# A change to a kernel

A Trainium2 kernel in raw Bass. Each change is traced through the code before it is run; then its result is given, and at the end why.

## The inputs

From the reference program:

~~~python
kernel_name = 'mk_gnn_resnorm_d4_gnn_r32_e3b3e5'
~~~

The reference program's inputs, by name, type and shape:

~~~text
x: float32 [3125, 64]
src: int32 [103125]
dst: int32 [103125]
edge_type_8: int32 [103125]
node_vec1: float32 [3125, 1]
L0_gnn_W1_out: float32 [64, 64]
L0_gnn_W1_back: float32 [64, 64]
L0_gnn_W2_out: float32 [64, 64]
L0_gnn_W2_back: float32 [64, 64]
L1_gnn_W1: float32 [128, 128]
L1_gnn_b1: float32 [128]
L1_gnn_W2: float32 [128, 64]
L1_gnn_b2: float32 [64]
L2_gnn_l1_wq: float32 [64, 128]
L2_gnn_l1_bq: float32 [128]
L2_gnn_l1_wk: float32 [64, 128]
L2_gnn_l1_bk: float32 [128]
L2_gnn_l1_wv: float32 [64, 128]
L2_gnn_l1_bv: float32 [128]
L2_gnn_l1_ws: float32 [64, 64]
L2_gnn_l1_bs: float32 [64]
L2_gnn_l2_wq: float32 [64, 128]
L2_gnn_l2_bq: float32 [128]
L2_gnn_l2_wk: float32 [64, 128]
L2_gnn_l2_bk: float32 [128]
L2_gnn_l2_wv: float32 [64, 128]
L2_gnn_l2_bv: float32 [128]
L2_gnn_l2_ws: float32 [64, 64]
L2_gnn_l2_bs: float32 [64]
L3_gnn_weight: float32 [2, 8, 64, 64]
L3_gnn_root: float32 [2, 64, 64]
L3_gnn_bias: float32 [2, 64]
~~~

## The kernel

This version passes the check below. Parts that the changes do not touch are left out, as marked.

~~~python
import concourse.bass as bass
from concourse import mybir
from concourse.alu_op_type import AluOpType as ALU
from contextlib import ExitStack, contextmanager
import itertools
F32 = mybir.dt.float32
I32 = mybir.dt.int32
I16 = mybir.dt.int16
F16 = mybir.dt.float16
BF16 = mybir.dt.bfloat16
U16 = mybir.dt.uint16
ACT = mybir.ActivationFunctionType
AX = mybir.AxisListType
ds = bass.ds
P = 128
N = 3125
E = 103125
# ... lines 18 to 20 left out
NP = W * P
TAIL = N - (W - 1) * P
T = -(-E // P)
CH = -(-T // P)
NT = CH * P
FULL_T = E // P
LAST_T = E - FULL_T * P
CN = 16
HC = 3 * D + 2
NO_NODE = 4000.0
CUT = 512
# ... lines 32 to 39 left out
NEG = -1e30
_serial = itertools.count()
class Own:
    def __init__(self, eng, sem):
        self.eng, self.sem, self.base, self.n = eng, sem, 0, 0
    def at(self, base):
        self.base, self.n = base, 0
# ... lines 47 to 49 left out
    def wait(self):
        self.eng.wait_ge(self.sem, self.base + self.n)
# ... lines 52 to 54 left out
def wait_alone(eng, sem, value, passed):
    eng.wait_ge(sem, value)
    eng.sem_inc(passed, 1)
# ... lines 58 to 60 left out
    def sem(self, name):
        self.sems.append(self.nc.alloc_semaphore(name))
        return self.sems[-1]
# ... lines 64 to 68 left out
def allocate(nc, ctx):
    k = Kept(nc)
    def sb(name, shape, dt):
        return ctx.enter_context(nc.sbuf_tensor(name, shape, dt))
# ... lines 73 to 76 left out
    k.src_t = sb("src_t", [P, NT], F32)
    k.dst_t = sb("dst_t", [P, NT], F32)
    k.msg_row = sb("msg_row", [P, NT], I32)
    k.typ = sb("typ", [P, NT], F32)
# ... lines 81 to 92 left out
    k.cnt_windows = NP // CN
    k.cnt_fixed = 4
    k.cnt_row = sb("cnt_row", [1, k.cnt_windows, 4], I32)
    k.cnt_spans = nc.dram_tensor("count_spans", [k.cnt_windows, 4], I32).ap()
    k.rounds = nc.dram_tensor("neighbour_rounds", [W, 4], I32).ap()
    k.rounds_row = sb("rounds_row", [1, W, 4], I32)
    k.ways = nc.dram_tensor("neighbour_ways", [1, 4], I32).ap()
    k.at = nc.dram_tensor("count_rows", [W, P, NP], BF16).ap()
    k.a = nc.dram_tensor("count_panels", [W, P, W, P], BF16).ap()
    k.packed = nc.dram_tensor("type_panels", [W, P, W, P], U16).ap()
# ... lines 103 to 108 stand in the diff
    k.agg = sb("agg", [P, W, 2, D], F32)
    k.parts = sb("parts", [P, W, 2, HC], BF16)
def allocate_edges(nc, ctx, k):
    sb = lambda n, s, d: ctx.enter_context(nc.sbuf_tensor(n, s, d))
    k.p = sb("p", [P, W, 2 * D], F32)
def allocate_attention(nc, ctx, k):
    sb = lambda n, s, d: ctx.enter_context(nc.sbuf_tensor(n, s, d))
    k.qt = sb("qt", [P, NP], F32)
    k.kt = sb("kt", [P, NP], F32)
    k.va = sb("va", [P, W, 2 * D], F32)
def allocate_relations(nc, ctx, k):
    sb = lambda n, s, d: ctx.enter_context(nc.sbuf_tensor(n, s, d))
    k.hp = sb("hp", [P, W, NREL, HC], BF16)
def prepare(nc, k, x, src, dst, edge_type, node_vec1):
    with ExitStack() as ctx:
        sb = lambda n, s, d: ctx.enter_context(nc.sbuf_tensor(n, s, d))
        sem = lambda n: k.sem(n)
# ... lines 126 to 128 left out
        rowf = sb("rowf", [P, NT], F32)
        tp = [ctx.enter_context(nc.psum_tensor(f"tp{j}", [P, 2 * CUT], F32)) for j in range(3)]
        blank, loaded, consts, floats, turned, kept = map(
            sem, ("blank", "loaded", "consts", "floats", "turned", "kept"))
        own_v, own_p = map(sem, ("prep_own", "prep_own_p"))
# ... lines 134 to 138 left out
        def _(sp):
# ... lines 140 to 150 left out
            sp.dma_start(k.vec[:, 0:W - 1],
                         node_vec1[0:(W - 1) * P, :].rearrange("(w p) a -> p (w a)", p=P),
                         allow_slow_non_contiguous=True).then_inc(loaded, 16)
            sp.dma_start(k.vec[0:TAIL, W - 1:W], node_vec1[(W - 1) * P:N, :]).then_inc(loaded, 16)
        @block.gpsimd
        def _(pool):
# ... lines 157 to 163 left out
            own.did(pool.memset(k.identb[:, :], 0.0))
            own.did(pool.memset(k.tri[:, :], 1.0))
            own.wait()
            for m in (k.ident, k.identb):
                pool.affine_select(out=m[:, :], in_=m[:, :], compare_op=ALU.not_equal, fill=1.0, base=0,
                                   pattern=[[-1, P]], channel_multiplier=1).then_inc(consts, 1)
            pool.affine_select(out=k.tri[:, :], in_=k.tri[:, :], compare_op=ALU.is_gt, fill=0.0, base=0,
                               pattern=[[1, P]], channel_multiplier=-1).then_inc(consts, 1)
            pool.iota(k.iota_p[:, :], pattern=[[1, P]], base=0, channel_multiplier=0,
# ... lines 173 to 178 stand in the diff
            v.wait_ge(loaded, 16 * 13)
            for j in range(3):
                v.tensor_copy(rawf[j][:, :, :], raw[j][:, :, :]).then_inc(floats, 1)
            v.wait_ge(floats, 2)
            v.tensor_reduce(t_min[:, :], rawf[1][:, :, :], AX.X, ALU.min)
            v.tensor_reduce(t_max[:, :], rawf[1][:, :, :], AX.X, ALU.max)
            for j, out in enumerate((k.src_t, k.dst_t, k.typ)):
                v.wait_ge(turned, j + 1)
                v.tensor_copy(out[:, :], tp[j][:, 0:NT]).then_inc(kept, 1)
            v.wait_ge(kept, 3)
            own.do(v.scalar_tensor_tensor(rowf[:, :], k.typ[:, :], float(NP), k.src_t[:, :], ALU.mult, ALU.add))
# ... lines 190 to 198 left out
def span_tables(nc, k, name, nodes, least, fixed, table, row_out):
    with ExitStack() as ctx:
        sb = lambda n, s, d: ctx.enter_context(nc.sbuf_tensor(f"{name}_{n}", s, d))
        sem = lambda n: k.sem(f"{name}_{n}")
        count = k.cnt_windows // 2
        lo = sb("lo", [count, 2], F32)
        hi = sb("hi", [count, 2], F32)
        hit = sb("hit", [count, 2, NT], F32)
        far = sb("far", [count, 2, NT], F32)
        place = sb("place", [count, NT], F32)
        ones = sb("ones", [count, count], F32)
        bound = sb("bound", [count, 4, 2], F32)
        row = sb("row", [count, 2, 4], I32)
        bc = [ctx.enter_context(nc.psum_tensor(f"{name}_bc{j}", [count, 2 * CUT], F32)) for j in range(2)]
        before_ps = ctx.enter_context(nc.psum_tensor(f"{name}_before", [count, CUT], F32))
        consts, spread, own_v, counted, before, tabled, stored = map(
            sem, ("consts", "spread", "own", "counted", "before", "tabled", "stored"))
        block = ctx.enter_context(nc.Block())
        @block.gpsimd
        def _(pool):
            pool.iota(lo[:, :], pattern=[[count * nodes, 2]], base=0, channel_multiplier=nodes,
                      allow_small_or_imprecise_dtypes=True).then_inc(consts, 1)
            pool.iota(hi[:, :], pattern=[[count * nodes, 2]], base=nodes - 1, channel_multiplier=nodes,
                      allow_small_or_imprecise_dtypes=True).then_inc(consts, 1)
# ... lines 223 to 228 stand in the diff
                for c in range(CH):
                    last = pe.matmul(bc[j][:, c * P:(c + 1) * P], t[:, c:c + 1].broadcast_to([P, count]),
                                     k.ident[:, :], start=True, stop=True, skip_group_check=True)
                last.then_inc(spread, 1)
            pe.wait_ge(counted, 1)
            pe.matmul(before_ps[:, 0:1], k.tri[0:count, 0:count], bound[:, 2, 0:1], start=True, stop=True)
            pe.matmul(before_ps[:, 1:2], ones[:, :], bound[:, 2, 0:1], start=True, stop=False)
            pe.matmul(before_ps[:, 1:2], k.tri[0:count, 0:count], bound[:, 2, 1:2], start=False,
                      stop=True).then_inc(before, 1)
        @block.vector
        def _(v):
            own = Own(v, own_v)
            v.wait_ge(consts, 4)
            v.wait_ge(spread, 2)
            for j in range(2):
                own.did(v.tensor_scalar(far[:, j, :], bc[0][:, 0:NT], lo[:, j:j + 1], None, ALU.is_ge))
            own.wait()
            for j in range(2):
                own.did(v.scalar_tensor_tensor(hit[:, j, :], bc[1][:, 0:NT], hi[:, j:j + 1], far[:, j, :],
                                               ALU.is_le, ALU.mult))
            own.wait()
            for j in range(2):
                own.did(v.scalar_tensor_tensor(far[:, j, :], place[:, :], 1.0, hit[:, j, :], ALU.add, ALU.mult))
            own.wait()
            own.did(v.tensor_reduce(bound[:, 1, :], far[:, :, :], AX.X, ALU.max))
            for j in range(2):
                own.did(v.scalar_tensor_tensor(hit[:, j, :], place[:, :], -float(NT), hit[:, j, :], ALU.add, ALU.mult))
# ... lines 256 to 268 left out
            v.wait_ge(before, 1)
# ... lines 270 to 272 left out
        def _(sp):
            sp.wait_ge(tabled, 1)
            sp.dma_start(table.rearrange("(j p) c -> p j c", j=2), row[:, :, :]).then_inc(stored, 16)
            sp.wait_ge(stored, 16)
            sp.dma_start(row_out[:, :, :], table.rearrange("(a w) c -> a w c", a=1)).then_inc(stored, 16)
            sp.wait_ge(stored, 32)
def load_row(eng, row, bounds):
    regs = [eng.alloc_register(f"row_{next(_serial)}") for _ in bounds]
    eng.load(regs, row)
    out = []
    for reg, (lo, hi) in zip(regs, bounds):
        kept = eng.alloc_register(f"row_{next(_serial)}")
        eng.reg_alu(kept, reg, lo, ALU.max)
        out.append(eng.snap(kept, min_val=lo, max_val=hi))
    return out
def count_edges(nc, k):
    with ExitStack() as ctx:
        sb = lambda n, s, d: ctx.enter_context(nc.sbuf_tensor(f"cnt_{n}", s, d))
        sem = lambda n: k.sem(f"cnt_{n}")
        SETS = 4
        FIX = k.cnt_fixed
        WC = k.cnt_windows
        LO = W * CN
        PER = P // CN
        src_i = sb("src_i", [P, NT], I32)
        dst_i = sb("dst_i", [P, NT], I32)
# ... lines 299 to 329 stand in the diff
            own.did(v.tensor_copy(src_i[:, :], k.src_t[:, :]))
            own.did(v.tensor_copy(dst_i[:, :], k.dst_t[:, :]))
            own.do(v.tensor_scalar(power[:, :], k.typ[:, :], 2.0, 127.0, ALU.mult, ALU.add))
            for out, of, amount, op in ((part[0], src_i, P.bit_length() - 1, ALU.arith_shift_right),
                                        (part[1], src_i, P - 1, ALU.bitwise_and),
                                        (part[2], dst_i, CN.bit_length() - 1, ALU.arith_shift_right),
                                        (part[3], dst_i, CN - 1, ALU.bitwise_and),
                                        (power, power, 23, ALU.arith_shift_left)):
                own.did(v.tensor_scalar(out[:, :], of[:, :], amount, None, op))
            own.wait()
# ... lines 340 to 389 stand in the diff
                for u in range(SETS):
                    first, end, place = following[u % 2]
                    pe.wait_ge(copied, w + u + 1)
# ... lines 393 to 402 stand in the diff
                        fixed(w, u, s)
# ... lines 404 to 419 stand in the diff
                if u == 0:
                    act.wait_ge(stored, m * 32 + 32)
                at = act.snap(m % 2) if not isinstance(w, int) else m % 2
                for c in range(2):
                    last = act.activation(
# ... lines 425 to 441 stand in the diff
                sp.wait_ge(copied, m * PER + (PER + SETS))
                for out, of in zip((k.a, k.packed), panel):
                    sp.dma_start(out[ds(m, 1)].rearrange("m p b n -> p (m b) n"),
                                 of[:, ds(m % 2, 1), :, :].rearrange("p a b n -> p (a b) n")).then_inc(stored, 16)
                wait_alone(sp, stored, m * 32 + 96, passed[1])
def turn_nodes(nc, k, source, func, name):
    with ExitStack() as ctx:
        sem = lambda n: k.sem(n)
        ps = ctx.enter_context(nc.psum_tensor(f"{name}_ps", [D, 7 * CUT], F32))
        turned, copied = sem(f"{name}_turned"), sem(f"{name}_copied")
        block = ctx.enter_context(nc.Block())
        @block.tensor
        def _(pe):
            for s, (c, wd) in enumerate(SLICES):
                for j in range(wd // P):
                    w = c // P + j
                    last = pe.transpose(ps[:, w * P:(w + 1) * P], source[:, w, :], k.ident[:, :])
                last.then_inc(turned, 1)
        @block.scalar
        def _(act):
            for s, (c, wd) in enumerate(SLICES):
                act.wait_ge(turned, s + 1)
                act.activation(k.xt[0:D, c:c + wd], ps[:, c:c + wd], func).then_inc(copied, 1)
# ... lines 465 to 467 left out
def conv_features(nc, k, w_out, w_back, name):
    with ExitStack() as ctx:
        sb = lambda n, s, d: ctx.enter_context(nc.sbuf_tensor(f"{name}_{n}", s, d))
        sem = lambda n: k.sem(f"{name}_{n}")
# ... lines 472 to 476 left out
        scale = sb("scale", [D, 2], F32)
        rest = sb("rest", [P, W * 2 * D], F32)
        ps = ctx.enter_context(nc.psum_tensor(f"{name}_ps", [P, 7 * CUT], F32))
        loaded, own_v, var_ok, std_ok, normed, products, copied = map(
            sem, ("loaded", "own", "var_ok", "std_ok", "normed", "products", "copied"))
# ... lines 482 to 487 left out
        def _(v):
# ... lines 489 to 499 left out
            v.tensor_scalar(k.xt[0:D, :], k.xt[0:D, :], scale[:, 0:1], scale[:, 1:2],
                            ALU.mult, ALU.add).then_inc(normed, 1)
            v.wait_ge(copied, len(SLICES))
# ... lines 503 to 516 left out
        def _(act):
            act.wait_ge(var_ok, 1)
            act.activation(std[:, :], mv[:, 1:2], ACT.Sqrt, bias=eps[:, 0:1]).then_inc(std_ok, 1)
            for s, (c, wd) in enumerate(SLICES):
                act.wait_ge(products, s + 1)
                act.activation(k.y[:, c // P:(c + wd) // P, :, :].rearrange("p w c d -> p (w c d)"),
                               ps[:, c:c + wd], ACT.Copy).then_inc(copied, 1)
# ... lines 524 to 532 left out
def conv_sums(nc, k, first, name):
    with ExitStack() as ctx:
        sb = lambda n, s, d: ctx.enter_context(nc.sbuf_tensor(f"{name}_{n}", s, d))
        sem = lambda n: k.sem(f"{name}_{n}")
# ... lines 537 to 548 left out
        turned, copied, own_v, summed, read, panel_read = map(
            sem, ("turned", "copied", "own", "summed", "read", "panel_read"))
# ... lines 551 to 570 left out
        def _(pe):
# ... lines 572 to 576 left out
            def window(w, u):
                pe.wait_ge(panel_in[u], (w - u) * 8 + 16)
                def turn(g):
                    b, n = GRP[g]
                    pe.wait_ge(copied, w * NG + g + 1)
# ... lines 582 to 593 left out
                if first:
                    pe.wait_ge(copied, (w + 1) * NG + 2)
# ... lines 596 to 605 left out
        def _(act):
            if not first:
                return
            act.sem_inc(copied, 2)
            for u in range(2):
                act.sem_inc(rows_out[u], 16)
            def window(w, u):
                act.wait_ge(rows_out[u], (w - u) * 8 + 16)
                act.wait_ge(summed, w + 1)
                for g, (b, n) in enumerate(GRP):
                    act.wait_ge(turned, w * NG + g + 1)
                    act.activation(rows[u][:, b * P:(b + n) * P], tps[g % 2][:, 0:n * P], ACT.Copy).then_inc(copied, 1)
                act.wait_ge(copied, (w + 1) * NG + 2)
# ... lines 619 to 658 left out
def conv_result(nc, k, name):
    with ExitStack() as ctx:
        sb = lambda n, s, d: ctx.enter_context(nc.sbuf_tensor(f"{name}_{n}", s, d))
        sem = lambda n: k.sem(f"{name}_{n}")
# ... lines 663 to 665 left out
        own_v, deg_ok, root_ok = map(sem, ("own", "deg_ok", "root_ok"))
# ... lines 667 to 684 left out
def add_and_norm(nc, k, scale, name):
    with ExitStack() as ctx:
        sb = lambda n, s, d: ctx.enter_context(nc.sbuf_tensor(f"{name}_{n}", s, d))
        sem = lambda n: k.sem(f"{name}_{n}")
# ... lines 689 to 692 left out
        own_v, var_ok, std_ok = map(sem, ("own", "var_ok", "std_ok"))
# ... lines 694 to 711 left out
        def _(act):
            act.wait_ge(var_ok, 1)
            act.activation(var[:, :], var[:, :], ACT.Sqrt, bias=eps[:, 0:1], scale=1.0 / D).then_inc(std_ok, 1)
def edge_features(nc, k, w1, b1):
    with ExitStack() as ctx:
        sb = lambda n, s, d: ctx.enter_context(nc.sbuf_tensor(f"ef_{n}", s, d))
        sem = lambda n: k.sem(f"ef_{n}")
# ... lines 719 to 729 left out
        row = sb("row", [W, 4], I32)
        ps = [ctx.enter_context(nc.psum_tensor(f"ef_ps{u}", [P, CUT], F32)) for u in range(4)]
        pt = [ctx.enter_context(nc.psum_tensor(f"ef_pt{u}", [W, CUT], F32)) for u in range(3)]
        po = ctx.enter_context(nc.psum_tensor("ef_po", [P, CUT], F32))
        loaded, own_v, wt_ok, most_ok, most_t, products, kept, rounds_ok, before, over_ok, spread, row_ok, stored = map(
            sem, ("loaded", "own", "wt_ok", "most_ok", "most_t", "products", "kept", "rounds_ok", "before",
# ... lines 736 to 740 left out
        def _(sp):
# ... lines 742 to 745 left out
            sp.dma_start(k.rounds[:, :], row[:, :]).then_inc(stored, 16)
            sp.wait_ge(stored, 16)
            sp.dma_start(k.rounds_row[:, :, :], k.rounds.rearrange("(a w) c -> a w c", a=1)).then_inc(stored, 16)
            sp.dma_start(k.ways[:, :], way[:, :]).then_inc(stored, 16)
            sp.wait_ge(kept, len(PAIRS))
            sp.dma_start(k.q.rearrange("(w p) h -> p w h", p=P), qs[:, :, :]).then_inc(stored, 16)
            sp.wait_ge(stored, 64)
        @block.vector
        def _(v):
# ... lines 755 to 782 left out
            v.wait_ge(before, 1)
# ... lines 784 to 793 left out
        def _(pe):
# ... lines 795 to 800 left out
            pe.matmul(pt[2][:, 0:1], k.tri[0:W, 0:W], rounds[:, :], start=True, stop=True).then_inc(before, 1)
# ... lines 802 to 813 left out
        def _(act):
            for n, (w, m) in enumerate(PAIRS):
# ... lines 816 to 818 left out
                act.activation(qs[:, w:w + m, :], both[:, :, 1, :], ACT.Copy).then_inc(kept, 1)
def edge_maxima(nc, k, w2, b2, narrow):
    with ExitStack() as ctx:
        name = "en" if narrow else "ew"
        sb = lambda n, s, d: ctx.enter_context(nc.sbuf_tensor(f"{name}_{n}", s, d))
        sem = lambda n: k.sem(f"{name}_{n}")
        H = 2 * D
        F = 4
        SLOTS = 4
# ... lines 828 to 831 left out
        place = sb("place", [P, NP], I16)
# ... lines 833 to 837 left out
        first = sb("first", [P, W], F32)
        none = sb("none", [P, 8], F32)
        idx = sb("idx", [P, RING, 8], I32)
        now = [sb(f"now{u}", [P, F], I32) for u in range(SLOTS)]
# ... lines 842 to 850 left out
        consts, found, raw_free, own_v, own_x, own_y, arrived, added, taken, now_ok, lined = map(
# ... lines 852 to 857 left out
        passed = [sem(f"passed{e}") for e in range(4)]
        block = ctx.enter_context(nc.Block())
        def once(eng):
            at = 0 if narrow else 1
# ... lines 862 to 864 left out
        def all_rounds(eng):
            rounds, before = window_rounds(eng, W - 1)
# ... lines 867 to 879 left out
        def _(pool):
            with once(pool):
                pool.iota(place[:, :], pattern=[[-1, NP]], base=NP, channel_multiplier=0,
                          allow_small_or_imprecise_dtypes=True).then_inc(consts, 1)
# ... lines 884 to 904 left out
        def _(v):
            with once(v):
# ... lines 907 to 917 left out
                def search(w, piece):
# ... lines 919 to 937 left out
                    for b in blocks:
                        c, wd = BLOCKS[b]
                        row = left[:, c:c + wd]
# ... lines 941 to 952 left out
                def find(w, g):
# ... lines 954 to 956 left out
                    one = first[:, ds(w, 1)]
# ... lines 958 to 1077 left out
        def _(act):
            with once(act):
# ... lines 1080 to 1082 left out
                with act.Fori(0, all_rounds(act), 2) as g:
                    here = act.snap(gathered, min_val=16 * F)
# ... lines 1085 to 1100 left out
def attention_features(nc, k, wq, bq, wk, bk, wv, bv, ws, bs, name):
    with ExitStack() as ctx:
        sb = lambda n, s, d: ctx.enter_context(nc.sbuf_tensor(f"{name}_{n}", s, d))
        sem = lambda n: k.sem(f"{name}_{n}")
# ... lines 1105 to 1113 left out
        row = lambda b: b.rearrange("(a n) -> a n", a=1)
# ... lines 1115 to 1153 left out
def attention(nc, k, name):
    with ExitStack() as ctx:
        sb = lambda n, s, d: ctx.enter_context(nc.sbuf_tensor(f"{name}_{n}", s, d))
        sem = lambda n: k.sem(f"{name}_{n}")
# ... lines 1158 to 1163 left out
        def slot(j):
# ... lines 1165 to 1189 left out
        turned, lined, summed, outed, backed, done, own_v, passed_v, passed_p, passed_e = map(
# ... lines 1191 to 1217 left out
        def _(pool):
            def ready(w, u):
# ... lines 1220 to 1230 left out
        def _(act):
            def mask(w, u):
                act.wait_ge(mask_in[u], (w - u) * 8 + 16)
                act.activation(no_row[u][:, :], no_row[u][:, :], ACT.Relu, bias=huge[:, 0:1],
                               scale=NEG).then_inc(masked, 1)
# ... lines 1236 to 1333 left out
        def _(v):
# ... lines 1335 to 1347 left out
            def find_top(w, u):
# ... lines 1349 to 1352 left out
                wait_alone(v, own_v, own.base + own.n, passed_v)
# ... lines 1354 to 1364 left out
            def finish(w, u, starts):
# ... lines 1366 to 1371 left out
                for h in range(2):
# ... lines 1373 to 1375 left out
                    wait_alone(v, own_v, own.base + own.n, passed_v)
# ... lines 1377 to 1403 left out
def relation_features(nc, k, weight, root, bias, first, name):
    with ExitStack() as ctx:
        sb = lambda n, s, d: ctx.enter_context(nc.sbuf_tensor(f"{name}_{n}", s, d))
        sem = lambda n: k.sem(f"{name}_{n}")
# ... lines 1408 to 1410 left out
        ps = [ctx.enter_context(nc.psum_tensor(f"{name}_ps{u}", [P, CUT], F32)) for u in range(6)]
        rs = [ctx.enter_context(nc.psum_tensor(f"{name}_rs{u}", [P, CUT], F32)) for u in range(2)]
        loaded, blank, products, kept, rooted, own_v, split = map(
            sem, ("loaded", "blank", "products", "kept", "rooted", "own", "split"))
        stored = [sem(f"stored{u}") for u in range(4)]
# ... lines 1416 to 1421 left out
        def _(sp):
            sp.dma_start(wt[0:D, 0:NREL, :], weight.rearrange("r d f -> d r f")).then_inc(loaded, 16)
            sp.dma_start(wt[0:D, NREL, :], root[:, :]).then_inc(loaded, 16)
            sp.dma_start(wt[D:D + 1, NREL, :], bias.rearrange("(a n) -> a n", a=1)).then_inc(loaded, 16)
            table = k.h.rearrange("(r w p) d -> w p r d", r=NREL, p=P)
            for w in range(W):
                sp.wait_ge(kept, w + 1)
                sp.dma_start(table[w], hs[w % 4][:, :, :]).then_inc(stored[w % 4], 16)
            for u in range(4):
                sp.wait_ge(stored[u], 16 * len(range(u, W, 4)))
        @block.vector
        def _(v):
# ... lines 1434 to 1438 left out
            for i in range(W + 2):
                if i < W:
                    v.wait_ge(kept, i + 1)
                    if i >= 4:
                        v.wait_ge(own_v, read[i - 4])
# ... lines 1444 to 1451 left out
                if i >= 2:
                    w = i - 2
                    v.wait_ge(own_v, done[w])
# ... lines 1455 to 1457 left out
        def _(pe):
            pe.wait_ge(loaded, 48)
            pe.wait_ge(blank, 1)
            for w in range(W):
# ... lines 1462 to 1465 left out
                at = k.xt[:, w * P:(w + 1) * P]
                pe.matmul(ps[w % 6][:, :], at, wt[:, 0:NREL, :].rearrange("p r d -> p (r d)"),
                          start=True, stop=True).then_inc(products, 1)
                pe.matmul(rs[w % 2][:, 0:D], at, wt[:, NREL, :], start=True, stop=True).then_inc(rooted, 1)
        @block.scalar
        def _(act):
            for w in range(W):
                act.wait_ge(products, w + 1)
                if w >= 4:
                    act.wait_ge(stored[w % 4], 16 * (w // 4))
                    act.wait_ge(split, w - 3)
                act.activation(hs[w % 4][:, :, :].rearrange("p r d -> p (r d)"), ps[w % 6][:, :], ACT.Copy)
                act.activation(k.hp[:, w, :, 0:D], ps[w % 6][:, :].rearrange("p (r d) -> p r d", r=NREL),
                               ACT.Copy).then_inc(kept, 1)
def relation_sums(nc, k, name):
    with ExitStack() as ctx:
        sb = lambda n, s, d: ctx.enter_context(nc.sbuf_tensor(f"{name}_{n}", s, d))
        sem = lambda n: k.sem(f"{name}_{n}")
# ... lines 1484 to 1491 left out
        ps = [ctx.enter_context(nc.psum_tensor(f"{name}_ps{u}", [P, 4 * CUT], F32)) for u in range(2)]
        packed_in = [sem(f"packed_in{u}") for u in range(2)]
        cut, made_a, made_v, used, freed, own_v = map(
            sem, ("cut", "made_a", "made_v", "used", "freed", "own"))
        passed = [sem(f"passed{e}") for e in range(3)]
# ... lines 1497 to 1502 left out
        def made(eng, w, r, e):
            by, sem_ = (BY_V, made_v) if r in BY_V else (BY_A, made_a)
            wait_alone(eng, sem_, w * len(by) + (by.index(r) + 1), passed[e])
# ... lines 1506 to 1514 left out
        def _(v):
            own = Own(v, own_v)
            def cut_out(w, u, r):
                wait_alone(v, used, w * NREL + (r + 1), passed[0])
                v.tensor_scalar(bits[r][:, :, :], packed[u][:, :, :], 2 * r, 3,
                                ALU.logical_shift_right, ALU.bitwise_and).then_inc(cut, 1)
            def number(w, r):
                wait_alone(v, cut, w * NREL + (r + 1 + 2 * NREL), passed[0])
                v.tensor_copy(count[r], bits[r][:, :, :]).then_inc(made_v, 1)
            def finish(w, u, begun):
                own.at(begun)
                wait_alone(v, used, w * NREL + 2 * NREL, passed[0])
# ... lines 1527 to 1537 left out
            def window(w, u):
                wait_alone(v, packed_in[u], (w - u) * 8 + 16, passed[0])
# ... lines 1540 to 1549 left out
        def _(act):
            def window(w, u):
                for r in BY_A:
                    act.wait_ge(cut, w * NREL + (r + 1 + 2 * NREL))
                    act.activation(count[r], bits[r][:, :, :], ACT.Copy).then_inc(made_a, 1)
            windows(act, window)
        @block.tensor
        def _(pe):
            pe.sem_inc(used, NREL)
            pe.sem_inc(freed, 2)
            def window(w, u):
                wait_alone(pe, freed, w + 1, passed[2])
                for r in range(NREL):
# ... lines 1563 to 1567 left out
                    last.then_inc(used, 1)
            windows(pe, window)
def relation_rest(nc, k, name):
    with ExitStack() as ctx:
        sb = lambda n, s, d: ctx.enter_context(nc.sbuf_tensor(f"{name}_{n}", s, d))
        sem = lambda n: k.sem(f"{name}_{n}")
        rel = sb("rel", [P, NREL], F32)
        row = sb("row", [P, 1], I32)
        got = sb("got", [P, D], F32)
        hot = sb("hot", [P, P], F32)
# ... lines 1578 to 1585 left out
        consts, laid, gathered, eaten, own_v, made, used, opened, closed = map(
            sem, ("consts", "laid", "gathered", "eaten", "own", "made", "used", "opened", "closed"))
        passed = [sem(f"passed{e}") for e in range(3)]
        block = ctx.enter_context(nc.Block())
        PER = P // CN
        def each_window(eng, begin, tile, end):
            windows = eng.value_load(k.ways[0:1, 2:3], min_val=1, max_val=W)
            most = eng.value_load(k.ways[0:1, 3:4], min_val=1, max_val=T + k.cnt_fixed + 1)
            nth, first, stop, cap = (eng.alloc_register(f"{name}_{n}") for n in ("nth", "first", "stop", "cap"))
            eng.reg_mov(nth, 1)
            with eng.Fori(0, windows) as w:
                bounds = ((0, T), (1, T + k.cnt_fixed + 1), (0, 1 << 20), (0, 1)) * PER
                found = load_row(eng, k.cnt_row[:, ds(w * PER, PER), :].rearrange("a w c -> a (w c)"), bounds)
# ... lines 1599 to 1612 left out
        def _(pool):
            pool.iota(rel[:, :], pattern=[[1, NREL]], base=0, channel_multiplier=0,
                      allow_small_or_imprecise_dtypes=True).then_inc(consts, 1)
            pool.sem_inc(eaten, 1)
            def tile(w, t, n):
                wait_alone(pool, eaten, n, passed[0])
                pool.tensor_copy(row[:, :], k.msg_row[:, ds(t, 1)]).then_inc(laid, 1)
                wait_alone(pool, laid, n, passed[0])
                pool.indirect_dma_start(out=got[:, :], out_offset=None, in_=k.h[:, :],
                                        in_offset=bass.IndirectOffsetOnAxis(ap=row[:, 0:1], axis=0)
                                        ).then_inc(gathered, 16)
            each_window(pool, lambda w: None, tile, lambda w: None)
        @block.vector
        def _(v):
            v.memset(zero[:, :], 0.0).then_inc(opened, 1)
            v.wait_ge(consts, 1)
            v.sem_inc(used, 1)
            def tile(w, t, n):
                wait_alone(v, used, n, passed[1])
                v.tensor_scalar(hot[:, :], k.iota_p[:, :], k.wbase[:, ds(w, 1)], k.dst_t[:, ds(t, 1)],
                                ALU.add, ALU.is_equal)
                v.tensor_scalar(kind[:, :], rel[:, :], k.typ[:, ds(t, 1)], None, ALU.is_equal).then_inc(own_v, 1)
                wait_alone(v, own_v, n, passed[1])
                wait_alone(v, gathered, n * 16, passed[1])
                v.tensor_tensor(spread[:, :, :], kind[:, :].unsqueeze(2).broadcast_to([P, NREL, D]),
                                got[:, :].unsqueeze(1).broadcast_to([P, NREL, D]), ALU.mult).then_inc(made, 1)
                wait_alone(v, made, n, passed[1])
                v.sem_inc(eaten, 1)
            def end(w):
# ... lines 1642 to 1655 left out
        def _(pe):
            def begin(w):
                wait_alone(pe, opened, w + 1, passed[2])
                for out in (sums, counts):
                    pe.matmul(out[:, :], zero[:, 0:P], zero[:, :], start=True, stop=True, skip_group_check=True)
            def tile(w, t, n):
                wait_alone(pe, made, n, passed[2])
                pe.matmul(sums[:, :], hot[:, :], spread[:, :, :].rearrange("p r d -> p (r d)"), start=False, stop=True,
                          skip_group_check=True)
                pe.matmul(counts[:, 0:NREL], hot[:, :], kind[:, :], start=False, stop=True,
                          skip_group_check=True).then_inc(used, 1)
            def end(w):
                pe.matmul(counts[:, CUT - NREL:CUT], zero[:, 0:P], zero[:, 0:NREL], start=True, stop=True,
                          skip_group_check=True).then_inc(closed, 1)
            each_window(pe, begin, tile, end)
def store_nodes(nc, k, out):
    with ExitStack() as ctx:
        stored = k.sem("out_stored")
        block = ctx.enter_context(nc.Block())
        @block.sync
        def _(sp):
            sp.dma_start(out[0:(W - 1) * P, :].rearrange("(w p) d -> p w d", p=P),
                         k.x[:, 0:W - 1, :]).then_inc(stored, 16)
            sp.dma_start(out[(W - 1) * P:N, :], k.x[0:TAIL, W - 1, :]).then_inc(stored, 16)
            sp.wait_ge(stored, 32)
def build(nc, x, src, dst, edge_type_8, node_vec1, *rest):
# ... lines 1682 to 1690 stand in the diff
                turn_nodes(nc, k, k.z if n else k.x, ACT.Relu, f"c{n}t")
                conv_features(nc, k, a, b, f"c{n}f")
                conv_sums(nc, k, n == 0, f"c{n}s")
                conv_result(nc, k, f"c{n}r")
            add_and_norm(nc, k, 2.0, "n0")
        k.clear_semaphores()
        with ExitStack() as own:
            allocate_edges(nc, own, k)
            turn_nodes(nc, k, k.x, ACT.Copy, "et")
            edge_features(nc, k, weights[4], weights[5])
# ... lines 1701 to 1704 left out
        with ExitStack() as own:
            allocate_attention(nc, own, k)
            for n in range(2):
                turn_nodes(nc, k, k.z if n else k.x, ACT.Copy, f"a{n}t")
# ... lines 1709 to 1712 left out
        weight, root, bias = weights[24:27]
        with ExitStack() as own:
            allocate_relations(nc, own, k)
            for n in range(2):
                turn_nodes(nc, k, k.z if n else k.x, ACT.Copy, f"r{n}t")
# ... lines 1718 to 1742 left out
~~~

## The check

Each version is built for the chip and then run in the instruction-level simulator with its race detector on. The run must end, and the outputs must be finite and agree with the reference within bounds. A version can fail by a data race, a semaphore race, a deadlock, NaN or inf, wrong values, a read of memory that it has not written, or a refusal by the build. The simulator fills memory that was never written with NaN and refuses most reads of bytes that still belong to an earlier tile.

## Change 1, to the kernel above

~~~diff
--- before.py
+++ after.py
@@ -103,6 +103,8 @@
     k.q = nc.dram_tensor("edge_q", [NP, 2 * D], F32).ap()
     k.h = nc.dram_tensor("rel_h", [NREL * NP, D], F32).ap()
     return k
+def allocate_counts(nc, ctx, k):
+    k.window_keys = ctx.enter_context(nc.sbuf_tensor("window_keys", [P, k.cnt_windows * P], I16))
 def allocate_convolution(nc, ctx, k):
     sb = lambda n, s, d: ctx.enter_context(nc.sbuf_tensor(n, s, d))
     k.y = sb("y", [P, W, 2, D], F32)
@@ -173,6 +175,8 @@
                       allow_small_or_imprecise_dtypes=True).then_inc(consts, 1)
             pool.iota(k.wbase[:, :], pattern=[[P, W]], base=0, channel_multiplier=0,
                       allow_small_or_imprecise_dtypes=True).then_inc(consts, 1)
+            half = k.cnt_windows // 2 * P
+            pool.iota(k.window_keys[:, 0:half], pattern=[[1, half]], base=0, channel_multiplier=0)
         @block.vector
         def _(v):
             own = Own(v, own_v)
@@ -223,6 +227,8 @@
             pool.iota(place[:, :], pattern=[[1, NT]], base=0, channel_multiplier=0,
                       allow_small_or_imprecise_dtypes=True).then_inc(consts, 1)
             pool.memset(ones[:, :], 1.0).then_inc(consts, 1)
+            half = k.cnt_windows // 2 * P
+            pool.iota(k.window_keys[:, half:2 * half], pattern=[[1, half]], base=half, channel_multiplier=0)
         @block.tensor
         def _(pe):
             for j, t in enumerate((k.t_max, k.t_min)):
@@ -299,31 +305,40 @@
         part = [sb(f"part{j}", [P, NT], I32) for j in range(4)]
         power = sb("power", [P, NT], I32)
         iota_l = sb("iota_l", [P, LO], F16)
-        iota_k = sb("iota_k", [P, P], F32)
-        kbase = sb("kbase", [P, WC], F32)
         keys = sb("keys", [P, NT, 3], F32)
-        here = [sb(f"here{u}", [P, P], I16) for u in range(SETS)]
         now = [sb(f"now{u}", [P, FIX, 3], F32) for u in range(SETS)]
-        hot_k = sb("hot_k", [P, 2, FIX, 2, P], BF16)
+        hot_k = sb("hot_k", [P, 2, FIX, P], BF16)
+        hot_w = sb("hot_w", [P, 2, FIX, P], BF16)
         hot_l = sb("hot_l", [P, 2, FIX, LO], BF16)
-        more_k = sb("more_k", [P, 2, 2, P], BF16)
+        more_k = sb("more_k", [P, 2, P], BF16)
+        more_w = sb("more_w", [P, 2, P], BF16)
         more_l = sb("more_l", [P, 2, LO], BF16)
         panel = [sb(f"panel{u}", [P, 2, W, P], dt) for u, dt in enumerate((BF16, U16))]
         ps = [ctx.enter_context(nc.psum_tensor(f"cnt_ps{u}", [P, 2 * CUT], F32)) for u in range(SETS)]
-        iotas, own_v, ready, laid, hots, used, more_hots, more_used, copied, stored = map(
-            sem, ("iotas", "own", "ready", "laid", "hots", "used", "more_hots", "more_used", "copied", "stored"))
-        passed = [sem(f"passed{e}") for e in range(3)]
+        iotas, own_v, ready, laid, hots, weighted, used, more_hots, more_weighted, more_used, copied, stored = map(
+            sem, ("iotas", "own", "ready", "laid", "hots", "weighted", "used", "more_hots", "more_weighted",
+                  "more_used", "copied", "stored"))
+        passed = [sem(f"passed{e}") for e in range(4)]
         block = ctx.enter_context(nc.Block())
         STEPS = FIX // 2
+        one = lambda t, slot: t[:, ds(slot, 1), :].rearrange("p a n -> p (a n)")
         def spans(eng, w):
             bounds = ((0, T), (FIX + 1, T + FIX + 1), (NT - T, NT + WC * (T + FIX + 1)), (0, 1)) * 2
-            found = load_row(eng, k.cnt_row[:, ds(w, 2), :].rearrange("a w c -> a (w c)"), bounds)
+            row = k.cnt_row[:, w:w + 2, :] if isinstance(w, int) else k.cnt_row[:, ds(w, 2), :]
+            found = load_row(eng, row.rearrange("a w c -> a (w c)"), bounds)
             return found[0:3], found[4:7]
         @block.gpsimd
         def _(pool):
-            for t, step in ((iota_l, 1), (iota_k, 1), (kbase, P)):
-                pool.iota(t[:, :], pattern=[[step, t.shape[1]]], base=0, channel_multiplier=0,
-                          allow_small_or_imprecise_dtypes=True).then_inc(iotas, 1)
+            pool.iota(iota_l[:, :], pattern=[[1, LO]], base=0, channel_multiplier=0,
+                      allow_small_or_imprecise_dtypes=True).then_inc(iotas, 1)
+            pool.wait_ge(ready, 1)
+            pool.sem_inc(hots, SETS * STEPS)
+            with pool.Fori(0, WC - SETS + 1, SETS) as w:
+                for u in range(SETS):
+                    if u % 2 == 0:
+                        found = spans(pool, w + u)
+                    wait_alone(pool, hots, w * STEPS + (u + 1) * STEPS, passed[3])
+                    pool.tensor_copy(now[u][:, :, :], keys[:, ds(found[u % 2][0], FIX), :]).then_inc(laid, 1)
         @block.vector
         def _(v):
             own = Own(v, own_v)
@@ -340,50 +355,48 @@
             own.did(v.scalar_tensor_tensor(keys[:, :, 0], part[0][:, :], float(CN), part[3][:, :], ALU.mult, ALU.add))
             own.did(v.scalar_tensor_tensor(keys[:, :, 1], part[2][:, :], float(P), part[1][:, :], ALU.mult, ALU.add))
             own.do(v.tensor_copy(keys[:, :, 2], power[:, :].bitcast(F32)))
-            v.wait_ge(iotas, 3)
+            v.wait_ge(iotas, 1)
             v.sem_inc(ready, 1)
             v.sem_inc(more_used, NT + FIX + 1)
-            def tile(k2, lows, u, low_at, key_at, power_at):
-                v.tensor_scalar(k2[0], here[u][:, :], key_at, None, ALU.is_equal)
-                v.tensor_scalar(k2[1], here[u][:, :], key_at, power_at, ALU.is_equal, ALU.mult)
+            def tile(hot, lows, here, low_at, key_at):
+                v.tensor_scalar(hot, here, key_at, None, ALU.is_equal)
                 return v.tensor_scalar(lows, iota_l[:, :], low_at, None, ALU.is_equal)
-            def fixed(w, u, s):
+            def fixed(w, u, s, here):
                 v.wait_ge(used, w * STEPS + (u * STEPS + s + 1))
                 for j in (2 * s, 2 * s + 1):
-                    last = tile([hot_k[:, u % 2, j, c, :] for c in range(2)], hot_l[:, u % 2, j, :], u,
-                                *(now[u][:, j, c:c + 1] for c in range(3)))
+                    last = tile(hot_k[:, u % 2, j, :], hot_l[:, u % 2, j, :], here,
+                                *(now[u][:, j, c:c + 1] for c in range(2)))
                 last.then_inc(hots, 1)
             with v.Fori(0, WC - SETS + 1, SETS) as w:
                 following = spans(v, w)
                 for u in range(SETS):
                     first, end, place = following[u % 2]
+                    here = k.window_keys[:, ds(v.snap((w + u) * P), P)]
                     v.wait_ge(laid, w + u + 1)
-                    fixed(w, u, 0)
+                    fixed(w, u, 0, here)
                     with v.Fori(first + FIX, end) as t:
                         at = v.snap(t + place)
                         v.wait_ge(more_used, at)
                         slot = v.snap(at % 2)
-                        tile([more_k[:, ds(slot, 1), c, :].rearrange("p a n -> p (a n)") for c in range(2)],
-                             more_l[:, ds(slot, 1), :].rearrange("p a n -> p (a n)"), u,
-                             *(keys[:, ds(t, 1), c] for c in range(3))).then_inc(more_hots, 1)
+                        tile(one(more_k, slot), one(more_l, slot), here,
+                             *(keys[:, ds(t, 1), c] for c in range(2))).then_inc(more_hots, 1)
                     if u == 1:
                         following = spans(v, w + 2)
                     for s in range(1, STEPS):
-                        fixed(w, u, s)
+                        fixed(w, u, s, here)
         @block.tensor
         def _(pe):
             pe.sem_inc(used, 2 * STEPS)
-            pe.sem_inc(more_hots, NT + FIX)
             pe.wait_ge(ready, 1)
-            def tile(u, k2, lows, fresh):
-                for c in range(2):
-                    last = pe.matmul(ps[u][:, c * CUT:c * CUT + LO], k2[c], lows, start=fresh, stop=True,
+            def tile(u, hot, hot_with, lows, fresh):
+                for c, keys_ in enumerate((hot, hot_with)):
+                    last = pe.matmul(ps[u][:, c * CUT:c * CUT + LO], keys_, lows, start=fresh, stop=True,
                                      skip_group_check=True)
                 return last
             def fixed(w, u, s):
-                pe.wait_ge(hots, w * STEPS + (u * STEPS + s + 1))
+                pe.wait_ge(weighted, w * STEPS + (u * STEPS + s + 1))
                 for j in (2 * s, 2 * s + 1):
-                    last = tile(u, [hot_k[:, u % 2, j, c, :] for c in range(2)], hot_l[:, u % 2, j, :], j == 0)
+                    last = tile(u, hot_k[:, u % 2, j, :], hot_w[:, u % 2, j, :], hot_l[:, u % 2, j, :], j == 0)
                 last.then_inc(used, 1)
             with pe.Fori(0, WC - SETS + 1, SETS) as w:
                 following = spans(pe, w)
@@ -393,10 +406,9 @@
                     fixed(w, u, 0)
                     with pe.Fori(first + FIX, end) as t:
                         at = pe.snap(t + place)
-                        wait_alone(pe, more_hots, at + 1, passed[0])
+                        wait_alone(pe, more_weighted, at + 1, passed[0])
                         slot = pe.snap(at % 2)
-                        tile(u, [more_k[:, ds(slot, 1), c, :].rearrange("p a n -> p (a n)") for c in range(2)],
-                             more_l[:, ds(slot, 1), :].rearrange("p a n -> p (a n)"), False).then_inc(more_used, 1)
+                        tile(u, one(more_k, slot), one(more_w, slot), one(more_l, slot), False).then_inc(more_used, 1)
                     if u == 1:
                         following = spans(pe, w + 2)
                     for s in range(1, STEPS):
@@ -404,16 +416,16 @@
         @block.scalar
         def _(act):
             act.sem_inc(copied, SETS)
+            act.sem_inc(stored, 64)
+            act.sem_inc(more_hots, NT + FIX)
+            act.sem_inc(more_weighted, NT + FIX)
             act.wait_ge(ready, 1)
-            def lay_two(w, u):
-                row = k.cnt_row[:, w + u:w + u + 2, :] if isinstance(w, int) else k.cnt_row[:, ds(w + u, 2), :]
-                bounds = ((0, T), (0, T + FIX + 1), (0, NT + WC * (T + FIX + 1)), (0, 1)) * 2
-                found = load_row(act, row.rearrange("a w c -> a (w c)"), bounds)
-                for j in range(2):
-                    set_ = (u + j) % SETS
-                    act.activation(now[set_][:, :, :], keys[:, ds(found[4 * j], FIX), :], ACT.Copy)
-                    act.activation(here[set_][:, :], iota_k[:, :], ACT.Identity,
-                                   bias=kbase[:, ds(w + (u + j), 1)]).then_inc(laid, 1)
+            def fixed(w, u, s):
+                act.wait_ge(hots, w * STEPS + ((u + SETS) * STEPS + s + 1))
+                for j in (2 * s, 2 * s + 1):
+                    last = act.activation(hot_w[:, u % 2, j, :], hot_k[:, u % 2, j, :], ACT.Copy,
+                                          scale=now[u % SETS][:, j, 2:3])
+                last.then_inc(weighted, 1)
             def keep(w, u):
                 act.wait_ge(used, w * STEPS + (u + 3) * STEPS)
                 m = act.snap(w // PER) if not isinstance(w, int) else w // PER
@@ -425,17 +437,27 @@
                         panel[c][:, ds(at, 1), :, u * CN:(u + 1) * CN].rearrange("p a b n -> p (a b) n"),
                         ps[u % SETS][:, c * CUT:c * CUT + LO].rearrange("p (b n) -> p b n", n=CN), ACT.Copy)
                 last.then_inc(copied, 1)
-            act.sem_inc(stored, 64)
-            lay_two(0, 0)
-            with act.Fori(0, WC - 2 * PER + 1, PER) as w:
+            def eight(w, before):
+                following = spans(act, w)
                 for u in range(PER):
-                    keep(w, u)
-                    if u % 2 == 0:
-                        lay_two(w, u + 2)
-            for u in range(PER):
-                keep(WC - PER, u)
-                if u % 2 == 0 and u + 2 < PER:
-                    lay_two(WC - PER, u + 2)
+                    first, end, place = following[u % 2]
+                    fixed(w, u, 0)
+                    if u or before is not None:
+                        keep(w if u else before, u - 1 if u else PER - 1)
+                    with act.Fori(first + FIX, end) as t:
+                        at = act.snap(t + place)
+                        act.wait_ge(more_hots, at + 1)
+                        slot = act.snap(at % 2)
+                        act.activation(one(more_w, slot), one(more_k, slot), ACT.Copy,
+                                       scale=keys[:, ds(t, 1), 2]).then_inc(more_weighted, 1)
+                    if u % 2 == 1 and u + 1 < PER:
+                        following = spans(act, w + (u + 1))
+                    for s in range(1, STEPS):
+                        fixed(w, u, s)
+            eight(0, None)
+            with act.Fori(PER, WC - PER + 1, PER) as w:
+                eight(w, act.snap(w - PER))
+            keep(WC - PER, PER - 1)
         @block.sync
         def _(sp):
             with sp.Fori(0, W) as m:
@@ -1682,9 +1704,11 @@
     weights, out = rest[:-1], rest[-1]
     with ExitStack() as ctx:
         k = allocate(nc, ctx)
-        prepare(nc, k, x, src, dst, edge_type_8, node_vec1)
-        span_tables(nc, k, "cnt_spans", CN, k.cnt_fixed + 1, k.cnt_fixed, k.cnt_spans, k.cnt_row)
-        count_edges(nc, k)
+        with ExitStack() as own:
+            allocate_counts(nc, own, k)
+            prepare(nc, k, x, src, dst, edge_type_8, node_vec1)
+            span_tables(nc, k, "cnt_spans", CN, k.cnt_fixed + 1, k.cnt_fixed, k.cnt_spans, k.cnt_row)
+            count_edges(nc, k)
         with ExitStack() as own:
             allocate_convolution(nc, own, k)
             for n, (a, b) in enumerate((weights[0:2], weights[2:4])):
~~~

### Trace

1. The diff, in order.
   - `allocate_counts` adds `window_keys`, [P, 25600] I16.
   - `prepare` and `span_tables` each add a Pool iota filling one half of it.
   - `count_edges` drops `iota_k`, `kbase` and `here`. It splits the weighted one-hots into `hot_w` and `more_w`, and adds the semaphores `weighted` and `more_weighted` and a fourth `passed`.
   - Pool now fills `now[u]` by `tensor_copy`, gated by `hots` and raising `laid`.
   - Vector builds only the unweighted one-hots and reads columns 0 and 1 of `now`.
   - PE waits on `weighted` and `more_weighted`.
   - ACT loses `lay_two` and gains `fixed`, the extra-tile loop and `eight`; `keep` is moved.
   - `build` scopes `window_keys` over the first three phases.

2. Constants. W = 25, NP = 3200, T = 806, CH = 7, NT = 896, WC = 200, PER = 8, FIX = 4, STEPS = 2, SETS = 4, LO = 400. Does `window_keys` hold the right numbers? `half` = 100*128 = 12800. The first iota gives 0..12799 and the second 12800..25599, below 32767. Window n reads columns 128n..128n+127, which hold 128n+i. Key column 1 is `part[2]*P + part[1]`, which has the same form. The last window, 199, ends at column 25599, in bounds.

3. Are those iotas ordered before Vector reads them, having no `then_inc`? Both precede `iota_l` on Pool, and `iota_l` raises `iotas`, for which Vector runs `v.wait_ge(iotas, 1)`. The Trainium skill's GPSIMD page has each Q7 core take instruction N+1 after its share of N, with completion needing all eight cores. The signalled `iota_l` therefore follows both fills.

4. Do the new iotas build? They omit `allow_small_or_imprecise_dtypes`, while the I16 iota for `place` passes it. The Trainium skill does not say whether I16 needs the flag, so this stays an open risk and no finding.

5. Space. The count phase uses 7168+14336+3584+800+10752+192+2048+2048+6400+512+512+1600+25600 = 75552 bytes, plus 51200 for `window_keys`, giving 126752. The kept buffers printed are of the order of tens of KiB. The total cannot be formed exactly, but nothing printed brings it near 208 KiB.

6. `used`, `hot_k` and `hot_w`. PE starts `used` at 4. Vector at window n, step s waits 2n+s+1. For n = 2, s = 0 this is 5, so PE has finished window 0, step 0. ACT writes `hot_w` only after Vector's matching `hots`, so the same wait covers the slot parity `u % 2`. At n = 199, s = 1 the wait is 400, which is PE's window 197 finished. Reuse of `hot_w` is closed.

7. Extra tiles. `more_used` starts at 901 and Vector waits `at`. ACT adds 900 to both `more_hots` and `more_weighted` on its own queue, then waits `more_hots >= at+1`. PE waits `more_weighted >= at+1`. With the first `at` = 900, Vector waits 900 (met), ACT waits 901 (one Vector tile), PE waits 901 (one ACT tile). At `at` = 902 Vector needs 902, PE's first tile, before refilling slot 0. Could ACT's initial 900 mix badly with Vector's increments? ACT is the only waiter on `more_hots` and its own addition comes first. No fault here.

8. `keep` and deadlock. ACT runs `fixed(w, u, 0)` and then `keep` for window n-1, waiting `used >= 2(n+2)`. Since `used` starts at 4, that is windows 0..n-1 complete. PE can complete window n-1 because ACT has already weighted both its steps. PE at window n waits `copied >= n+1` with 4 given, so it needs only window n-4 kept. For n = 8, `before` = 0 and u = 7 give `used >= 20` = 4+16. The final `keep(192, 7)` waits 384+20 = 404 = 4+400. The cycle is open everywhere.

9. Seeding of `hots`. Pool adds 8 after `ready`, before any `laid`. Vector raises `hots` only after a `laid`, so the 8 always comes first. ACT at window 0, step 0 waits (0+4)*2+0+1 = 9, and at step 1 waits 10. These are Vector's first and second increments.

10. Who releases `now[u]`? Pool writes it with `pool.tensor_copy(now[u][:, :, :], keys[...])` after `wait_alone(pool, hots, w * STEPS + (u + 1) * STEPS, passed[3])`. For windows 0 to 3 the values are 2, 4, 6, 8, met by the seed. For window 4 (w = 4, u = 0) the value is 8+2 = 10, meaning Vector has built both steps of window 0. That protects Vector's reads of columns 0 and 1.

11. Does it protect ACT's reads? ACT's `fixed` uses `scale=now[u % SETS][:, j, 2:3]`. In window 0, step 1 it waits `hots >= 10` and then reads `now[0]`, rows 2 and 3, column 2. Pool's overwrite of all of `now[0]` for window 4 is released by the same `hots >= 10`. Even step 0, released at 9, may be unfinished when 10 arrives.

12. Is there an indirect edge from ACT to Pool? Pool waits only on `ready`, `hots` and its own `passed[3]`. `hots` comes from Vector. Vector's window 0, step 1 waits `used >= 2`, met by the initial 4, and `laid >= 1`, from Pool. Neither carries ACT's `weighted` of window 0. Pool's span loads read `cnt_row`, which ACT only reads too. No edge exists.

13. A middle trip: window 100 has Pool wait 202, while ACT's window 96, step 1 waits (96+4)*2+2 = 202. For window 199 Pool waits 400 and ACT's window 195, step 1 waits (195+4)*2+2 = 400. `used` bounds Vector's lead by two windows, but ACT's last read of window n stays unordered with Pool's write for n+4. Formerly ACT itself wrote `now` and Vector was its only reader, so the new ACT reader has no release.

14. Weighing. The pair in steps 10 to 13 overlaps in bytes (column 2 of rows 2 and 3), is a write against a read on two engines, and is unordered on every schedule. A race detector should name it in the first windows; wrong weights would be a later symptom. The iota flag is a lesser build risk. The forecast is a data race on `now[0]` between Pool's `tensor_copy` and ACT's scale operand.

Verdict before the run: it fails with a data race (chance of passing: 6 in 100).

### Result

The version failed with a data race.

~~~text
RaceCondition: Single-core race (core 0)
WRITE(cnt_now0) without proper synchronization with prior op READ(cnt_now0) which is Activation instruction #1, but this WRITE is only synchronized with Activation instructions through #0.
Prior Instruction I-1010 : ACT Activation wait:S[cnt_hots]>=9 out=[dt.bfloat16@cnt_hot_w_set:[[1024, 128], [1, 128]]] in=[dt.bfloat16@cnt_hot_k_set:[[1024, 128], [1, 128]], 0, dt.float32@cnt_now0_set+2:[[12, 128], [1, 1]], 0] func=ActivationFunctionType.Copy 
Current Instruction I-285 :  PL TensorCopy out=[dt.float32@cnt_now0_set:[[12, 128], [1, 12]]] in=[dt.float32@cnt_keys_set:R[Pool_tmp_290][[2688, 128], [1, 12]]]  update:S[cnt_laid]++1
~~~

## Trying a fix

Steps 10 to 13 found it: the Pool TensorCopy into `cnt_now0` is released by `hots`, while the Activation behind `hots>=9` still reads its column 2. Pool must instead follow ACT's `weighted` for four windows back, which also carries Vector's reads; the seed moves there.

~~~diff
--- before.py
+++ after.py
@@ -333,10 +333,9 @@
                       allow_small_or_imprecise_dtypes=True).then_inc(iotas, 1)
             pool.wait_ge(ready, 1)
-            pool.sem_inc(hots, SETS * STEPS)
             with pool.Fori(0, WC - SETS + 1, SETS) as w:
                 for u in range(SETS):
                     if u % 2 == 0:
                         found = spans(pool, w + u)
-                    wait_alone(pool, hots, w * STEPS + (u + 1) * STEPS, passed[3])
+                    wait_alone(pool, weighted, w * STEPS + (u + 1) * STEPS, passed[3])
                     pool.tensor_copy(now[u][:, :, :], keys[:, ds(found[u % 2][0], FIX), :]).then_inc(laid, 1)
         @block.vector
@@ -395,5 +394,5 @@
                 return last
             def fixed(w, u, s):
-                pe.wait_ge(weighted, w * STEPS + (u * STEPS + s + 1))
+                pe.wait_ge(weighted, w * STEPS + ((u + SETS) * STEPS + s + 1))
                 for j in (2 * s, 2 * s + 1):
                     last = tile(u, hot_k[:, u % 2, j, :], hot_w[:, u % 2, j, :], hot_l[:, u % 2, j, :], j == 0)
@@ -420,7 +419,8 @@
             act.sem_inc(more_hots, NT + FIX)
             act.sem_inc(more_weighted, NT + FIX)
+            act.sem_inc(weighted, SETS * STEPS)
             act.wait_ge(ready, 1)
             def fixed(w, u, s):
-                act.wait_ge(hots, w * STEPS + ((u + SETS) * STEPS + s + 1))
+                act.wait_ge(hots, w * STEPS + (u * STEPS + s + 1))
                 for j in (2 * s, 2 * s + 1):
                     last = act.activation(hot_w[:, u % 2, j, :], hot_k[:, u % 2, j, :], ACT.Copy,
~~~

With 8 seeded, Pool's wait for window 4 is `weighted >= 10`: ACT has weighted both steps of window 0, each behind Vector's `hots`. PE's first wait becomes 9 and ACT's first `hots` wait 1. All `weighted` increments come from ACT in order, and every new edge points four windows back, so no cycle forms. The remaining risk is a later fault in the extra-tile loop or the values that the early stop hid. Chance of passing: 85 in 100.

The patched version passed the check.

The run confirms the new release: the race is gone and nothing hid behind it, on the simulator, since the patched version was not run on a chip. The patch cures the fault. Pool's refill of `now[u]` gives up the overlap it had with ACT's last weighing, which is order the cure requires. The "must" of the try is too strict: a wait on PE's `used` for the window four back would order the refill too, since PE raises it only after its wait on `weighted`. The count shifts were tested only together, and no other printed place needs mending.

## Why change 1 failed

A buffer's rewrite must be ordered after every reader; this comes from the message and the code. The Trainium skill's architecture overview says engines run in parallel and unsynchronised access is a real hazard. Before the change ACT itself wrote `now`, behind the `used` wait in `keep`, and only Vector read it. On a chip, a late ACT could take window 4's weights; not run.

The trace in hindsight. Steps 10 to 13 decided it. Step 11 led with step 1, rows 2 and 3, but also covered step 0, the read that the message names.

Step 12 has one false clause: "Pool waits only on `ready`, `hots` and its own `passed[3]`". `wait_alone` waits on `sem` and only increments `passed`, so in the failing version Pool waits on `ready` and `hots` alone; the finding stands.

The result settles step 4: the build accepted the I16 iotas without the flag. Step 5's total and step 7's first `at` = 900 rested on left-out lines; the build also accepted the space, and the patched version ran the extra-tile counts to the end.

To carry over. When a change gives a rotating buffer a new reader on another engine, or moves its writer to another engine, check that the wait before the rewrite is ordered, directly or through other engines, after every reader's completion on the old contents, and not only after an earlier stage.
